# A change to a kernel

A Trainium2 kernel in raw Bass. Each change is traced through the code before it is run; then its result is given, and at the end why.

## The inputs

From the reference program:

~~~python
kernel_name = 'mk_conv_seq_d1_conv_nchw192_552333'
_drawn_inputs = setup_inputs
def setup_inputs(seed: int = 0):
    np.random.seed(seed)
    _w = jnp.asarray
    def _rec_inputs():
        import jax
        import jax.numpy as jnp
        _gk = jax.random.key(seed)
        x = -4.65e-05 + 0.9999 * jax.random.normal(jax.random.fold_in(_gk, 1), (4, 192, 256, 256), jnp.float32)
        return x
    x = _rec_inputs()
    def _L0_conv_setup():
        import jax, jax.numpy as jnp
        import numpy as np
        DIM = 192
        K = 3
        RED = 4
        B, H, W = (4, 256, 256)
        EPS = 1e-05
        def _make_mask():
            m = np.ones((DIM, 1, K, K), np.float32)
            m[:, :, K // 2, K // 2:] = 0.0
            m[:, :, K // 2 + 1:] = 0.0
            return jnp.asarray(m)
        MASK = _make_mask()
        key = jax.random.key(seed)
        ks = jax.random.split(key, 4)
        r = DIM // RED
        return {'x': jax.random.normal(ks[0], (B, DIM, H, W), jnp.float32), 'w1': jax.random.normal(ks[1], (r, DIM), jnp.float32) * 0.05, 'gamma': jnp.ones((r,), jnp.float32), 'beta': jnp.zeros((r,), jnp.float32), 'running_mean': jnp.zeros((r,), jnp.float32), 'running_var': jnp.ones((r,), jnp.float32), 'w2': jax.random.normal(ks[2], (DIM * K * K, r), jnp.float32) * 0.05, 'b2': jnp.zeros((DIM * K * K,), jnp.float32), 'bias': jnp.zeros((DIM,), jnp.float32)}
    _L0_conv_all = _L0_conv_setup()
    _L0_conv_in = {k: v for k, v in _L0_conv_all.items() if k in ('w1', 'gamma', 'beta', 'running_mean', 'running_var', 'w2', 'b2', 'bias', )}
    del _L0_conv_all
    return {
        "x": x,
        "L0_conv_w1": _L0_conv_in["w1"],
        "L0_conv_gamma": _L0_conv_in["gamma"],
        "L0_conv_beta": _L0_conv_in["beta"],
        "L0_conv_running_mean": _L0_conv_in["running_mean"],
        "L0_conv_running_var": _L0_conv_in["running_var"],
        "L0_conv_w2": _L0_conv_in["w2"],
        "L0_conv_b2": _L0_conv_in["b2"],
        "L0_conv_bias": _L0_conv_in["bias"],
    }
def setup_inputs(seed=0):
    import zlib
    import numpy as np
    out = dict(_drawn_inputs(seed))
    spreads = {'L0_conv_gamma': (1.0, 0.2),
     'L0_conv_beta': (0.0, 0.1),
     'L0_conv_running_mean': (0.0, 0.1),
     'L0_conv_running_var': (1.0, 0.6),
     'L0_conv_b2': (0.0, 0.1),
     'L0_conv_bias': (0.0, 0.1)}
    factors = {'L0_conv_w1': 8.0}
    for name, (base, spread) in spreads.items():
        noise = np.random.default_rng([zlib.crc32(name.encode()), seed]).standard_normal(out[name].shape)
        drawn = base * np.exp(spread * noise) if base else spread * noise
        out[name] = jnp.asarray(drawn.astype(out[name].dtype))
    for name, factor in factors.items():
        out[name] = (out[name] * factor).astype(out[name].dtype)
    return out
~~~

## The kernel

This version passes the check below.

~~~python
from contextlib import ExitStack
import numpy as np
import concourse.bass as bass
from concourse import mybir
F32 = mybir.dt.float32
ALU = mybir.AluOpType
ACT = mybir.ActivationFunctionType
B, C, H, W = 4, 192, 256, 256
HID = C // 4
TAPS = 4
EPS = 1e-5
P = 128
CG = 64
GPB = C // CG
TPG = 16
TPB = GPB * TPG
ROWS = 8
FREE = ROWS * W
RA = 4
AF = RA * W
PE_TAPS = (1, 0, 2)
MATS = 5
NT = B * TPB
S = 24
LEAD = 4
KEEP = S - LEAD
OTHERS = TPB - KEEP
PASS = 8
OUT = 3
BUSY = TPB - LEAD
BANK = 512
HI = 64
KH = GPB * TAPS // 2
PARTS = ((0, TAPS), (TAPS, KH), (KH, GPB * TAPS))
assert TPB % S == 0 and (OTHERS - LEAD) % PASS == 0 and PASS == 2 * LEAD
def ring(m):
    return (KEEP + (m if m < LEAD else (m - LEAD) % PASS)) % S
def order(pb, kind, m):
    return pb * TPB + (m if kind == "pass" else OTHERS + m)
def steps():
    before, at = [], [[] for _ in range(NT)]
    before += [("pass", 0, m) for m in range(OTHERS)] + [("keep", 0, r) for r in range(KEEP)]
    before += [("pass", 1, m) for m in range(LEAD)]
    for b in range(B):
        if b < B - 1:
            todo = [("pass", b + 1, m) for m in range(LEAD, OTHERS)] + [("again", b, j) for j in range(OTHERS)]
            todo += [("keep", b + 1, r) for r in range(KEEP)]
            for i in range(BUSY):
                at[b * TPB + i] += todo[len(todo) * i // BUSY:len(todo) * (i + 1) // BUSY]
            nxt = [("pass", b + 2, m) if b + 2 < B else ("again", b + 1, m) for m in range(LEAD)]
            for k in range(LEAD):
                at[b * TPB + BUSY + k].append(nxt[k])
        else:
            for j in range(LEAD, OTHERS):
                at[b * TPB + j - LEAD].append(("again", b, j))
    return before, at
BEFORE, LOADS = steps()
LAG = 2
LATE = 3
def slot_of(load):
    kind, b, m = load
    return ring(m) if kind == "pass" else m if kind == "keep" else (KEEP + m) % S
def counts():
    n, out = [0] * S, {}
    for load in BEFORE + [x for at in LOADS for x in at]:
        s = slot_of(load)
        n[s] += 16
        out[load] = (s, n[s])
    return out
LANDS = counts()
def pools():
    at = [[] for _ in range(NT + LAG)]
    for n, loads in enumerate(LOADS):
        for x in loads:
            kind, b, m = x
            if kind == "pass":
                at[n + LAG if n % TPB < BUSY else n // TPB * TPB + TPB].append(x)
            elif kind == "keep":
                at[(b - 1) * TPB + min(S + m + LATE, TPB - 1)].append(x)
    for k, x in enumerate(BEFORE[TPB:]):
        at[k // 2].insert(k % 2, x)
    return at
POOLS = pools()
def conv_kernel(nc, x, w1, gamma, beta, mean, var, w2, b2, bias, out):
    x_g = x.rearrange("b (g c) (h r) w -> (b g) (c h) (r w)", c=CG, h=2)
    out_g = out.rearrange("b (g c) (h r) w -> (b g) (c h) (r w)", c=CG, h=2)
    x_rows = x.rearrange("b (g c) (h r) w -> (b g) h r c w", c=CG, h=2)
    with ExitStack() as ctx:
        def sb(name, shape, dt=F32):
            return ctx.enter_context(nc.sbuf_tensor(name, shape, dt))
        def sem(name):
            return ctx.enter_context(nc.semaphore(name))
        slots = sb("slots", [P, S * FREE])
        outs = sb("outs", [P, OUT * FREE])
        halo = sb("halo", [P, W])
        mats = sb("mats", [P, MATS, P])
        w1_sb = sb("w1_sb", [P, GPB, HID])
        w2_sb = sb("w2_sb", [HI + HID + 1, KH, P])
        bias_sb = sb("bias_sb", [P, GPB])
        sums = sb("sums", [P, GPB, TPG])
        group_sums = sb("group_sums", [P, GPB])
        taps = sb("taps", [P, 2, GPB * TAPS])
        bn = sb("bn", [HI + HID, 8])
        h_sb = sb("h_sb", [HI + HID + 1, 1])
        GAMMA, BETA, MEAN, VAR, ROOT, RSTD, VAR_EPS, SHIFT = (bn[:, i:i + 1] for i in range(8))
        conv_ps = [ctx.enter_context(nc.psum_tensor(f"conv_ps{i}", [P, AF], F32)) for i in range(2)]
        hid_ps = ctx.enter_context(nc.psum_tensor("hid_ps", [P, BANK], F32))
        taps_ps = [ctx.enter_context(nc.psum_tensor(f"taps_ps{i}", [P, BANK], F32)) for i in range(3)]
        landed = [sem(f"landed{i}") for i in range(S)]
        stored = [sem(f"stored{i}") for i in range(OUT)]
        const_in = sem("const_in")
        halo_in = sem("halo_in")
        cleared = sem("cleared")
        ones_set = sem("ones_set")
        bn_set = sem("bn_set")
        pooled = sem("pooled")
        summed = sem("summed")
        hid_full = sem("hid_full")
        h_set = sem("h_set")
        taps_full = sem("taps_full")
        taps_set = sem("taps_set")
        mats_built = sem("mats_built")
        started = sem("started")
        first_tap_done = sem("first_tap_done")
        edge_done = sem("edge_done")
        ps_full = sem("ps_full")
        b_tap1 = sem("b_tap1")
        b_tap0 = sem("b_tap0")
        b_done = sem("b_done")
        done = sem("done")
        def slot(s):
            return slots[:, s * FREE:(s + 1) * FREE]
        def x_dram(b, i):
            return x_g[b * GPB + i // TPG][:, (i % TPG) * FREE:(i % TPG + 1) * FREE]
        def xt(n):
            return slot(n % TPB % S)
        def rows(t, lo, hi, c0=0, c1=W):
            return t.rearrange("p (r w) -> p r w", w=W)[:, lo:hi, c0:c1]
        def out_buf(n):
            return outs[:, n % OUT * FREE:(n % OUT + 1) * FREE]
        def tap(n, k):
            b, g = n // TPB, n % TPB // TPG
            return taps[:, b % 2, g * TAPS + k:g * TAPS + k + 1]
        def conv_load(n):
            b, i = n // TPB, n % TPB
            return LANDS["keep", b, i] if i < KEEP else LANDS["again", b, i - KEEP]
        def above(n):
            if n % TPG == 0:
                return halo[:, :]
            return xt(n - 1)[:, (ROWS - 1) * W:] if n % TPB % S == 0 else None
        block = ctx.enter_context(nc.Block())
        @block.sync
        def _(sp):
            def freed(m):
                sp.wait_ge(done, m + 1)
                if m % TPG < TPG - 1:
                    sp.wait_ge(edge_done, m + 2)
            def load(what):
                kind, b, m = what
                s, _ = LANDS[what]
                if kind == "pass":
                    if m < LEAD:
                        if b == 1:
                            sp.wait_ge(pooled, order(0, "pass", OTHERS - PASS + m) + 1)
                        elif b > 1:
                            freed((b - 1) * TPB - LEAD + m)
                    elif m < 2 * LEAD:
                        sp.wait_ge(pooled, order(b, "pass", m - LEAD) + 1)
                    elif m < 3 * LEAD:
                        if b:
                            freed((b - 1) * TPB + m - 2 * LEAD)
                    else:
                        sp.wait_ge(pooled, order(b, "pass", m - PASS) + 1)
                    i = KEEP + m
                elif kind == "keep":
                    if b:
                        freed((b - 1) * TPB + S + m)
                    elif m < LEAD:
                        sp.wait_ge(pooled, order(0, "pass", OTHERS - LEAD + m) + 1)
                    i = m
                else:
                    i = KEEP + m
                    if m < PASS and b < B - 1:
                        sp.wait_ge(pooled, order(b + 1, "pass", OTHERS - PASS + m) + 1)
                    else:
                        freed(b * TPB + i - S)
                sp.dma_start(slot(s), x_dram(b, i)).then_inc(landed[s], 16)
            def load_halo(g):
                if g:
                    sp.wait_ge(edge_done, (g - 1) * TPG + 1)
                else:
                    sp.wait_ge(cleared, 2)
                sp.dma_start(halo[1:P:2, :], x_rows[g][0, P - 1]).then_inc(halo_in, 16)
            for k, what in enumerate(BEFORE):
                load(what)
                if k == LEAD - 1:
                    sp.dma_start(w1_sb[:, :, :], w1).then_inc(const_in, 16)
                    for j, lo in enumerate((0, HI)):
                        sp.dma_start(w2_sb[lo:lo + HID, :, :], w2[j]).then_inc(const_in, 16)
                        sp.dma_start(w2_sb[lo + HID:lo + HID + 1, :, :], b2[j]).then_inc(const_in, 16)
                    sp.wait_ge(cleared, 2)
                    for lo in (0, HI):
                        for i, v in enumerate((gamma, beta, mean, var)):
                            sp.dma_start(bn[lo:lo + HID, i:i + 1], v.rearrange("(r a) -> r a", a=1))\
                              .then_inc(const_in, 16)
                    sp.dma_start(bias_sb[:, :], bias).then_inc(const_in, 16)
                    load_halo(0)
            for n in range(NT):
                for what in LOADS[n]:
                    load(what)
                if n % TPG == 4 and n // TPG + 1 < B * GPB:
                    load_halo(n // TPG + 1)
            for k in range(OUT):
                sp.wait_ge(stored[k], 32 * len(range(k, NT, OUT)))
        CONSTS = 16 * 14
        TAPS_SET = 3
        @block.gpsimd
        def _(gp):
            gp.memset(halo[:, :], 0.0).then_inc(cleared, 1)
            gp.memset(bn[:, :], 1.0).then_inc(cleared, 1)
            gp.memset(h_sb[:, :], 1.0).then_inc(ones_set, 1)
            for gg in range(B * GPB):
                b, g = gg // GPB, gg % GPB
                gp.wait_ge(taps_set, TAPS_SET * b + (1 if g == 0 else TAPS_SET))
                for j, k in enumerate(PE_TAPS):
                    m = 3 * gg + j
                    if m >= MATS:
                        if j < 2:
                            gp.wait_ge(ps_full, (gg - 1) * TPG)
                        else:
                            gp.wait_ge(first_tap_done, gg * TPG)
                    w = taps[:, b % 2, g * TAPS + k:g * TAPS + k + 1]
                    gp.affine_select(out=mats[:, m % MATS, :], in_=w.to_broadcast([P, P]),
                                     compare_op=ALU.is_equal, fill=0.0, base=0, pattern=[[-1, P]],
                                     channel_multiplier=1).then_inc(mats_built, 1)
        @block.scalar
        def _(act):
            def pool(what):
                kind, b, m = what
                s, lands = LANDS[what]
                i = KEEP + m if kind == "pass" else m
                act.wait_ge(landed[s], lands)
                act.activation(slot(s), slot(s), ACT.Copy, accum_out=sums[:, i // TPG, i % TPG:i % TPG + 1])\
                   .then_inc(pooled, 1)
            def store(n):
                i = n % TPG
                act.wait_ge(b_done, n + 1)
                act.dma_start(out_g[n // TPG][:, i * FREE + AF:(i + 1) * FREE], out_buf(n)[:, AF:])\
                   .then_inc(stored[n % OUT], 16)
                act.wait_ge(done, n + 1)
                act.dma_start(out_g[n // TPG][:, i * FREE:i * FREE + AF], out_buf(n)[:, 0:AF])\
                   .then_inc(stored[n % OUT], 16)
            def hidden(b):
                act.wait_ge(hid_full, b + 1)
                for lo in (0, HI):
                    act.activation(h_sb[lo:lo + HID, :], hid_ps[lo:lo + HID, 0:1], ACT.Relu,
                                   scale=GAMMA[lo:lo + HID, :], bias=SHIFT[lo:lo + HID, :]).then_inc(h_set, 1)
            def set_taps(b, part):
                lo, hi = PARTS[part]
                act.wait_ge(taps_full, 3 * b + part + 1)
                act.activation(taps[:, b % 2, lo:hi], taps_ps[part][:, 0:hi - lo], ACT.Copy).then_inc(taps_set, 1)
            def start(n):
                b, t, g = n // TPB, n % TPG, n % TPB // TPG
                s, lands = conv_load(n)
                act.wait_ge(landed[s], lands)
                if n >= OUT:
                    act.wait_ge(stored[n % OUT], 32 * (n // OUT))
                if t == 0:
                    act.wait_ge(taps_set, TAPS_SET * b + (1 if g == 0 else TAPS_SET))
                o = out_buf(n)
                act.activation(rows(o, 0, ROWS, 0, 1), bias_sb[:, g:g + 1].to_broadcast([P, ROWS]), ACT.Copy)
                act.activation(rows(o, 0, ROWS, 1, W), rows(xt(n), 0, ROWS, 0, W - 1), ACT.Identity, scale=tap(n, 3),
                               bias=bias_sb[:, g:g + 1]).then_inc(started, 1)
            first = BEFORE[:TPB]
            for what in first[:LEAD]:
                pool(what)
            act.wait_ge(bn_set, 1)
            act.activation(ROOT, VAR_EPS, ACT.Sqrt).then_inc(bn_set, 1)
            for what in first[LEAD:]:
                pool(what)
            act.wait_ge(bn_set, 11)
            act.wait_ge(ones_set, 1)
            hidden(0)
            set_taps(0, 0)
            start(0)
            for n in range(NT):
                b, i = n // TPB, n % TPB
                last_of_batch = i == TPB - 1
                if i == 0:
                    set_taps(b, 1)
                    set_taps(b, 2)
                if not last_of_batch:
                    start(n + 1)
                for what in POOLS[n]:
                    pool(what)
                if last_of_batch and n < NT - 1:
                    hidden(b + 1)
                    store(n)
                    set_taps(b + 1, 0)
                    start(n + 1)
                else:
                    store(n)
        @block.tensor
        def _(pe):
            def mm(out_ap, lhsT, rhs, start, stop):
                return nc.tensor.matmul(out_ap, lhsT, rhs, start=start, stop=stop)
            def net(b):
                pe.wait_ge(summed, b + 1)
                for lo in (0, HI):
                    for g in range(GPB):
                        last = mm(hid_ps[lo:lo + HID, 0:1], w1_sb[:, g, :], group_sums[:, g:g + 1],
                                  g == 0, g == GPB - 1)
                last.then_inc(hid_full, 1)
                for part, (first, end) in enumerate(PARTS):
                    lo = first // KH * HI
                    pe.wait_ge(h_set, 2 * b + (2 if lo else 1))
                    if b:
                        pe.wait_ge(taps_set, TAPS_SET * (b - 1) + part + 1)
                    for k in range(first, end):
                        last = mm(taps_ps[part][:, k - first:k - first + 1], w2_sb[lo:lo + HID + 1, k % KH, :],
                                  h_sb[lo:lo + HID + 1, :], True, True)
                    last.then_inc(taps_full, 1)
            pe.wait_ge(const_in, CONSTS)
            pe.wait_ge(pooled, TPB - 5)
            for _ in range(16):
                mm(hid_ps[0:HID, 0:GPB * HID], w1_sb[:, 0, :], w1_sb[:, :, :], True, True)
            net(0)
            for n in range(NT):
                b, i = n // TPB, n % TPB
                gg, t = n // TPG, n % TPG
                ps, x_n = conv_ps[n % 2], xt(n)
                s, lands = conv_load(n)
                d = [mats[:, (3 * gg + j) % MATS, :] for j in range(3)]
                if t == 0:
                    pe.wait_ge(halo_in, 16 * (gg + 1))
                pe.wait_ge(landed[s], lands)
                if n >= 2:
                    pe.wait_ge(done, n - 1)
                up = above(n)
                def taps_above(r, xr, ks):
                    nr = xr.shape[1] // W
                    for k in ks:
                        if k == 0:
                            last = mm(ps[:, r * W:(r + nr) * W], d[0], xr, True, False)
                        elif k == 1:
                            last = mm(rows(ps, r, r + nr, 1, W), d[1], rows(xr, 0, nr, 0, W - 1), False, False)
                        else:
                            last = mm(rows(ps, r, r + nr, 0, W - 1), d[2], rows(xr, 0, nr, 1, W), False, True)
                    return last
                if t == 0:
                    pe.wait_ge(mats_built, 3 * gg + 3)
                if up is not None:
                    taps_above(0, up, (0, 1, 2)).then_inc(edge_done, 1)
                    taps_above(1, x_n[:, 0:W], (0, 1, 2))
                    taps_above(2, x_n[:, W:3 * W], (0,)).then_inc(first_tap_done, 1)
                    taps_above(2, x_n[:, W:3 * W], (1, 2)).then_inc(ps_full, 1)
                else:
                    lo = s * FREE - W
                    taps_above(0, slots[:, lo:lo + 2 * W], (0,))
                    taps_above(2, x_n[:, W:3 * W], (0,)).then_inc(first_tap_done, 1)
                    taps_above(0, slots[:, lo:lo + 2 * W], (1, 2)).then_inc(edge_done, 1)
                    taps_above(2, x_n[:, W:3 * W], (1, 2)).then_inc(ps_full, 1)
                if i == TPB - 1 and n < NT - 1:
                    net(b + 1)
        @block.vector
        def _(dve):
            V = nc.vector
            dve.wait_ge(const_in, CONSTS)
            V.tensor_scalar(VAR_EPS, VAR, EPS, None, ALU.add).then_inc(bn_set, 1)
            dve.wait_ge(bn_set, 2)
            V.reciprocal(RSTD, ROOT).then_inc(bn_set, 1)
            dve.wait_ge(bn_set, 3)
            V.tensor_tensor(ROOT, RSTD, RSTD, ALU.mult).then_inc(bn_set, 1)
            dve.wait_ge(bn_set, 4)
            V.tensor_tensor(ROOT, ROOT, VAR_EPS, ALU.mult).then_inc(bn_set, 1)
            dve.wait_ge(bn_set, 5)
            V.tensor_scalar(ROOT, ROOT, -0.5, 1.5, ALU.mult, ALU.add).then_inc(bn_set, 1)
            dve.wait_ge(bn_set, 6)
            V.tensor_tensor(RSTD, RSTD, ROOT, ALU.mult).then_inc(bn_set, 1)
            dve.wait_ge(bn_set, 7)
            V.tensor_tensor(GAMMA, GAMMA, RSTD, ALU.mult).then_inc(bn_set, 1)
            dve.wait_ge(bn_set, 8)
            V.tensor_tensor(SHIFT, MEAN, GAMMA, ALU.mult).then_inc(bn_set, 1)
            dve.wait_ge(bn_set, 9)
            V.tensor_tensor(SHIFT, BETA, SHIFT, ALU.subtract).then_inc(bn_set, 1)
            dve.wait_ge(bn_set, 10)
            V.tensor_scalar(GAMMA, GAMMA, 1.0 / (H * W), None, ALU.mult).then_inc(bn_set, 1)
            def sum_groups(b):
                dve.wait_ge(pooled, (b + 1) * TPB)
                V.tensor_reduce(group_sums[:, :], sums[:, :, :], mybir.AxisListType.X, ALU.add).then_inc(summed, 1)
            def add_tap(o, xr, n, k):
                return V.scalar_tensor_tensor(o, xr, tap(n, k), o, ALU.mult, ALU.add)
            sum_groups(0)
            for n in range(NT):
                ob, ps, x_n = out_buf(n), conv_ps[n % 2], xt(n)
                dve.wait_ge(started, n + 1)
                add_tap(ob[:, AF:], x_n[:, AF - W:FREE - W], n, 1).then_inc(b_tap1, 1)
                dve.wait_ge(b_tap1, n + 1)
                add_tap(rows(ob, RA, ROWS, 1, W), rows(x_n, RA - 1, ROWS - 1, 0, W - 1), n, 0).then_inc(b_tap0, 1)
                dve.wait_ge(b_tap0, n + 1)
                add_tap(rows(ob, RA, ROWS, 0, W - 1), rows(x_n, RA - 1, ROWS - 1, 1, W), n, 2).then_inc(b_done, 1)
                if n % TPB == TPB - 1 and n < NT - 1:
                    sum_groups(n // TPB + 1)
                dve.wait_ge(ps_full, n + 1)
                V.tensor_tensor(ob[:, 0:AF], ob[:, 0:AF], ps[:, :], ALU.add).then_inc(done, 1)
_OUT = (B, C, H, W)
def kernel(**inputs):
    import concourse.bacc as bacc
    from concourse.bass_utils import run_bass_kernel_spmd
    a = {k.replace("L0_conv_", ""): np.asarray(v) for k, v in inputs.items()}
    w1 = np.ascontiguousarray(np.repeat(a["w1"].reshape(HID, GPB, CG).transpose(2, 1, 0), 2, axis=0))
    w2 = a["w2"].reshape(GPB, CG, 9, HID)[:, :, :TAPS, :]
    w2 = np.repeat(w2.transpose(3, 0, 2, 1).reshape(HID, 2, KH, CG), 2, axis=3)
    w2 = np.ascontiguousarray(w2.transpose(1, 0, 2, 3))
    b2 = a["b2"].reshape(GPB, CG, 9)[:, :, :TAPS]
    b2 = np.ascontiguousarray(np.repeat(b2.transpose(0, 2, 1).reshape(2, 1, KH, CG), 2, axis=3))
    bias = np.ascontiguousarray(np.repeat(a["bias"].reshape(GPB, CG).T, 2, axis=0))
    arrays = {"x": np.ascontiguousarray(a["x"]), "w1": w1, "gamma": a["gamma"], "beta": a["beta"],
              "mean": a["running_mean"], "var": a["running_var"], "w2": w2, "b2": b2, "bias": bias}
    nc = bacc.Bacc("TRN2", target_bir_lowering=False, num_devices=1, dynamic_dma_scratch_size=256)
    aps = [nc.dram_tensor(f"{k}_dram", v.shape, mybir.dt.from_np(v.dtype), kind="ExternalInput").ap()
           for k, v in arrays.items()]
    out = nc.dram_tensor("out_dram", _OUT, F32, kind="ExternalOutput").ap()
    conv_kernel(nc, *aps, out)
    r = run_bass_kernel_spmd(nc, [{f"{k}_dram": v for k, v in arrays.items()}], core_ids=[0])
    return r.results[0]["out_dram"]
~~~

## The check

Each version is built for the chip and then run in the instruction-level simulator with its race detector on. The run must end, and the outputs must be finite and agree with the reference within bounds. A version can fail by a data race, a semaphore race, a deadlock, NaN or inf, wrong values, a read of memory that it has not written, or a refusal by the build. The simulator fills memory that was never written with NaN and refuses most reads of bytes that still belong to an earlier tile.

## Change 1, to the kernel above

~~~diff
--- before.py
+++ after.py
@@ -28,6 +28,7 @@
 PASS = 8
 OUT = 3
 BUSY = TPB - LEAD
+MIXED = 8
 BANK = 512
 HI = 64
 KH = GPB * TAPS // 2
@@ -43,8 +44,13 @@
     before += [("pass", 1, m) for m in range(LEAD)]
     for b in range(B):
         if b < B - 1:
-            todo = [("pass", b + 1, m) for m in range(LEAD, OTHERS)] + [("again", b, j) for j in range(OTHERS)]
-            todo += [("keep", b + 1, r) for r in range(KEEP)]
+            todo = [("pass", b + 1, m) for m in range(LEAD, OTHERS)]
+            todo += [("again", b, j) for j in range(OTHERS - MIXED)]
+            late = [("again", b, j) for j in range(OTHERS - MIXED, OTHERS)]
+            for r in range(KEEP):
+                todo.append(("keep", b + 1, r))
+                if r % 2:
+                    todo += late[r // 2:r // 2 + 1]
             for i in range(BUSY):
                 at[b * TPB + i] += todo[len(todo) * i // BUSY:len(todo) * (i + 1) // BUSY]
             nxt = [("pass", b + 2, m) if b + 2 < B else ("again", b + 1, m) for m in range(LEAD)]
@@ -183,7 +189,7 @@
                     if m < PASS and b < B - 1:
                         sp.wait_ge(pooled, order(b + 1, "pass", OTHERS - PASS + m) + 1)
                     else:
-                        freed(b * TPB + i - S)
+                        freed(b * TPB + (i - S if b < B - 1 else max(i - S, (m - LEAD) * 3 // 2)))
                 sp.dma_start(slot(s), x_dram(b, i)).then_inc(landed[s], 16)
             def load_halo(g):
                 if g:
~~~

### Trace

1. Hunks. (a) New constant `MIXED = 8`, a Python integer only. (b) `steps()` reorders `todo` for b < 3: `again` j=20..27 are interleaved with the `keep` loads of batch b+1. This touches SP issue order, `LANDS`, `LOADS` and possibly `POOLS`. (c) In `load`, the `again` branch's `freed` argument for b = 3 becomes `max(i - S, (m - LEAD) * 3 // 2)`, touching waits on `done` and `edge_done`. No buffer, bank or shape changes.

2. Is every load still issued exactly once? TPB=48, S=24, KEEP=20, OTHERS=28. `todo` holds 24 passes (indices 0-23), again 0..19 (24-43), then keep 0, keep 1, late[0], keep 2, keep 3, late[1], and so on. At r=15, late[7] is added; at r=17 and r=19 `late[8:9]` and `late[9:10]` are empty. The total is 24+20+20+8 = 72, as before, so no key of `LANDS` is lost or doubled.

3. Does the issue order within a slot change? Again j=20..27 are tiles 40..47 in slots 16..23. Keep 16..19 take slots 16..19 and must follow again 20..23. Those are late[0..3], issued after keep 7 at the latest, before keep 16. Slots 20..23 are next taken by pass (b+2, 0..3), or again (3, 0..3), from `nxt`, after all of `todo`. Each slot sees the same sequence, and the counts in `LANDS` keep their values.

4. Are overwrites still guarded? Late tile 40 waits `freed(b*48+16)`: `done` >= 17 and `edge_done` >= 18 relative to the batch. Slot 16 held tile 16, and its last row is read by tile 17's upper taps, covered by that second wait. Tile 47 waits for tile 23, whose row tile 24 reads; `edge_done` >= 25 covers it. Keep r waits for tile 24+r, the slot's preceding occupant.

5. Could SP's in-order waits now cycle? late[k] feeds tile 40+k and follows keep 2k+1, which needs at most tile 25+2k done and tile 26+2k's edge. For k=0 that is 25 and 26 against 40; for k=4, 33 and 34 against 44; for k=7, 39 and 40 against 47. Always an earlier tile, and tile 40 itself was loaded by late[0]. Keep 19 waits for tile 43 and tile 44's edge; tile 44 is late[4], already issued.

6. Does a halo load get trapped? At n=36, `72*37//44` = 60 loads precede it, the last being keep 10 (index 59), waiting for tile 34 and edge 35. The halo serves tile 48. At n=20, 34 loads precede it, all in the unchanged prefix. Neither halo waits on its own consumer.

7. Can ACT block on a pool? Keep m is pooled at n=27+m, after `start(n+1)`. Its load needs at most tile 24+m done and the next edge, both startable by then. At n=39+k, `start` needs late[k], hence tile 25+2k; for n=46 that is tile 39, already stored by ACT.

8. Does the pooling order still match `order`? Passes occupy `todo[0:24]` unchanged, issued by n=14 and pooled by n=16 or so; keep pools are placed by m alone. `POOLS` is identical, so the `pooled` thresholds and `sum_groups` hold.

9. Last batch, with q=m-4: tile 24+q now waits for tile floor(1.5q), never earlier than q. For m=0..3, q=-4..-1: the second term is -6,-5,-3,-2, so `max` returns the old value. For q=1 it is tile 1, q=10 tile 15, q=23 tile 34 for loading tile 47. A cycle needs floor(1.5q)+1 >= 24+q, impossible up to q=23.

10. Halo in the last batch: at n=20, q=20 precedes it and waits for tile 30 and tile 31's edge. That stops just short of tile 32, which needs this halo. At n=4, q=4 waits for tile 6; the halo serves tile 16.

11. Does `freed` lose the edge wait when the argument hits 15 or 31? q=10 gives 15: only `done` >= 16, whereas slot 10's last row is read by tile 11's matmuls. `done` for tile 15 follows `dve.wait_ge(ps_full, n + 1)`, raised by a later matmul. The Trainium skill's TensorE page says matmuls start and complete in program order, so tile 11's reads are finished. The same chain covers q=21, where tile 31 follows tile 22.

12. Semaphore meaning: each reload still follows the consumers' waits on the previous `landed` value, through `pooled`, or through `done` and the PE chain. No new wait can be met by a different increment.

13. Weighing: steps 3, 5, 10 and 11 close the places where a fault could sit. The riskiest is the stretched last-batch wait, which could have trapped the halo for tile 32; `load_halo` at `n % TPG == 4` comes after q=20 and before q=21, so it goes through. A pass is forecast.

Verdict before the run: it passes the check (chance of passing: 95 in 100).

### Result

The version passed the check. It also gave the right result on a Trainium2 chip.

## Why change 1 passed

A near version failed with a data race:

~~~text
RaceCondition: Single-core race (core 0)
WRITE(slots) without proper synchronization with prior op READ(slots) which is PE instruction #951, but this WRITE is only synchronized with PE instructions through #950. The current op is SDMA packets on HWDGE queue of SP (qSPDynamicHW) engines 0,1,2,3,4,5,6,7,8,9,10,11,12,13,14,15 (#300 on engine 0).
Prior Instruction I-4161 :  PE Matmult out=[dt.float32@conv_ps0_set+513:[[1024, 128], [256, 2], [1, 255]]] in=[dt.float32@slots_set+41216:[[49152, 128], [256, 2], [1, 255]], dt.float32@mats_set:[[640, 128], [1, 128]]] start_tensor_calc=False stop_tensor_calc=False tile_size=(128, 128) tile_position=(0, 0) 
[cut]
~~~

From that version to this one:

~~~diff
--- before.py
+++ after.py
@@ -190,5 +190,5 @@
                         sp.wait_ge(pooled, order(b + 1, "pass", OTHERS - PASS + m) + 1)
                     else:
-                        freed(b * TPB + (i - S if b < B - 1 else (m - LEAD) * 3 // 2))
+                        freed(b * TPB + (i - S if b < B - 1 else max(i - S, (m - LEAD) * 3 // 2)))
                 sp.dma_start(slot(s), x_dram(b, i)).then_inc(landed[s], 16)
             def load_halo(g):
~~~

The place to break was the last batch's first four `again` loads. For b = 3 and m = 0..3, `(m - LEAD) * 3 // 2` gives -6, -5, -3, -2, but the slots 20..23 they overwrite last held batch 2's tiles 44..47, which is `i - S` = -4..-1. `max(i - S, ...)` keeps that bound.

The near version lacked only the `max`. Its message names a PE read at `slots_set+41216`, that is 20·2048 + 256: slot 20, row 1. The output `conv_ps0_set+513` makes it the k = 1 matmul of `taps_above(2, x_n[:, W:3 * W], (1, 2))`. With `mats_set` index 0 this fits tile 140 (gg = 8, 25 % 5 = 0). Load m = 0 asked only for tile 138. The earlier keep 19 had already waited `freed(139)`, hence `edge_done` >= 141, which likely is PE #950, tile 140's edge matmul. Nothing covered #951. With the `max`, `freed(140)` waits `done` >= 141, which follows `ps_full` of tile 140.

The rule, from the code and the message: a reload must wait for the last reader of its slot's previous tile. For q >= 0 the new bound is floor(1.5q) >= q, so it only waits later. The reordering in `todo` keeps each slot's sequence.

The trace in hindsight. The forecast was right. Step 9 decided it: for q = -4..-1 the second term is -6, -5, -3, -2, "so `max` returns the old value". It did not say which tiles those slots held, and step 13 ranked the halo wait as riskier. Recounted: 72 loads, index 59 is keep 10, q = 20 waits for tile 30 before `load_halo` for tile 32. The passing runs agree with the no-deadlock findings of steps 5, 6, 7 and 10. On PE order in step 11 the simulator pass settles nothing about the chip; the skill page and the code close it.

To carry over. When a slot-reuse wait is replaced by a formula, evaluate it for the first loads, negative arguments included, and compare each value with the tile that last held the slot. When it waits later, check what is queued behind it on the issuing engine.
